# A change to a kernel

A Trainium2 kernel in raw Bass. Each change is traced through the code before it is run; then its result is given, and at the end why.

## The inputs

From the reference program:

~~~python
kernel_name = 'mk_dlrm_tower_d1_rec_r8_4d5736'
~~~

The reference program's inputs, by name, type and shape:

~~~text
dense_ctx: float32 [512, 16]
ids: int32 [512, 32]
tbl_0: float32 [1250, 256]
tbl_1: float32 [1000, 256]
tbl_2: float32 [1000, 256]
tbl_3: float32 [1250, 256]
tbl_4: float32 [1250, 256]
tbl_5: float32 [1000, 256]
tbl_6: float32 [1000, 256]
tbl_7: float32 [12500, 256]
tbl_8: float32 [1000, 256]
tbl_9: float32 [1000, 256]
tbl_10: float32 [1250, 256]
tbl_11: float32 [12500, 256]
tbl_12: float32 [1000, 256]
tbl_13: float32 [1000, 256]
tbl_14: float32 [1250, 256]
tbl_15: float32 [1000, 256]
tbl_16: float32 [1250, 256]
tbl_17: float32 [1250, 256]
tbl_18: float32 [12500, 256]
tbl_19: float32 [1000, 256]
tbl_20: float32 [1000, 256]
tbl_21: float32 [1250, 256]
tbl_22: float32 [1250, 256]
tbl_23: float32 [1000, 256]
tbl_24: float32 [1000, 256]
tbl_25: float32 [1000, 256]
tbl_26: float32 [12500, 256]
tbl_27: float32 [1000, 256]
tbl_28: float32 [12500, 256]
tbl_29: float32 [1250, 256]
tbl_30: float32 [12500, 256]
tbl_31: float32 [1250, 256]
W_top1: float32 [512, 512]
b_top1: float32 [512]
W_top2: float32 [512, 256]
b_top2: float32 [256]
W_top3: float32 [256, 1]
~~~

## The kernel

This version passes the check below.

~~~python
from contextlib import ExitStack
import concourse.bass as bass
from concourse import mybir
P = 128
F = 32
D = 256
B = 512
DENSE = 16
H1, H2 = 512, 256
KD = D // P
FH = 4
HOT_ROWS = 1000
HP, HC = 125, 8
HH = HC // 2
UNIT = 32
FS = P // UNIT
SLOTS = F // FS
PAIRS = SLOTS // 2
TILE = 128
TILES = B // TILE
UNITS = TILE // UNIT
HOT_B = B - TILE
EX = P // F
GROUPS = UNIT // EX
QJ = F // EX
N1, N2 = H1 // P, H2 // P
HI, LO = 0, 1
def dlrm_program(nc, tables, row_ids, row_base, hot_ids, hot_row_number, dense_t, identity,
                 w1, w1_dense, b1, w2, b2, w3, y):
    f32, f32r, i32 = mybir.dt.float32, mybir.dt.float32r, mybir.dt.int32
    ACT = mybir.ActivationFunctionType
    ALU = mybir.AluOpType
    with ExitStack() as ctx:
        def sb(name, shape, dt=f32):
            return ctx.enter_context(nc.sbuf_tensor(name, shape, dt))
        def ps(name, shape):
            return ctx.enter_context(nc.psum_tensor(name, shape, f32))
        def sem(name):
            return ctx.enter_context(nc.semaphore(name))
        ids_sb = sb("ids_sb", [P, TILES * UNITS * SLOTS], i32)
        base_sb = sb("base_sb", [P, TILES * UNITS * SLOTS], i32)
        row_idx = sb("row_idx", [P, TILES * UNITS * SLOTS], i32)
        tile_idx = sb("tile_idx", [P, UNITS * SLOTS], i32)
        hot_ids_sb = sb("hot_ids_sb", [HP, FH, HOT_B], i32)
        hot_row_sb = sb("hot_row_sb", [HP, HC])
        one_hot = sb("one_hot", [HP, 2, HC, HOT_B], f32r)
        hot_table = sb("hot_table", [HP, 2, 2, HC, D], f32r)
        hot_t = sb("hot_t", [P, KD, HOT_B, FH])
        ident = sb("ident", [P, P])
        emb = sb("emb", [P, UNITS * SLOTS, D])
        emb_t = sb("emb_t", [P, 2, 2, KD, UNIT, F], f32r)
        feat = sb("feat", [P, QJ, B])
        dense_sb = sb("dense_sb", [DENSE, B])
        w1_sb = sb("w1_sb", [P, QJ, H1])
        w1_dense_sb = sb("w1_dense_sb", [DENSE, H1])
        w2_sb = sb("w2_sb", [P, N1, H2])
        w3_sb = sb("w3_sb", [P, N2])
        b1_sb = sb("b1_sb", [P, N1])
        b2_sb = sb("b2_sb", [P, N2])
        h1 = sb("h1", [P, N1, TILE])
        h2 = sb("h2", [P, N2, TILE])
        y_sb = sb("y_sb", [1, B])
        def staged(f, half):
            words = HH * D
            place = w1_sb[0:HP, :, :].rearrange("p a b -> p (a b)")
            return place[:, (f % 2 * 2 + half) * words:(f % 2 * 2 + half + 1) * words]
        def hot_part(f, half, part):
            return hot_table[:, f % 2, part, half * HH:(half + 1) * HH, :].rearrange("p k d -> p (k d)")
        tr_ps = [ps(f"tr_ps{i}", [P, KD, UNIT, 2 * FS]) for i in range(2)]
        dots_ps = ps("dots_ps", [P, GROUPS, 2, P])
        top_ps = [ps(f"top_ps{i}", [P, 4, TILE]) for i in range(2)]
        def hot_ps(c):
            return top_ps[c][:, 0:HOT_B // TILE, :].rearrange("p a b -> p (a b)")
        ids_loaded = sem("ids_loaded")
        hot_row_loaded = sem("hot_row_loaded")
        hot_ids_loaded = [sem(f"hot_ids_loaded{f}") for f in range(FH)]
        table_loaded = [[sem(f"table_loaded{f}_{half}") for half in range(2)] for f in range(FH)]
        ident_loaded = sem("ident_loaded")
        weights_loaded = sem("weights_loaded")
        idx_based = sem("idx_based")
        idx_ready = sem("idx_ready")
        units_begun = sem("units_begun")
        gathered = [[sem(f"gathered{u}_{p}") for p in range(PAIRS)] for u in range(UNITS)]
        one_hot_ready = sem("one_hot_ready")
        hi_split = sem("hi_split")
        lo_split = sem("lo_split")
        hot_done = sem("hot_done")
        hot_copied = sem("hot_copied")
        transposed = sem("transposed")
        pair_hi = sem("pair_hi")
        pair_lo = sem("pair_lo")
        hot_hi = sem("hot_hi")
        hot_lo = sem("hot_lo")
        dots_done = sem("dots_done")
        hi_lo_out = sem("hi_lo_out")
        extracted = sem("extracted")
        l1_done = sem("l1_done")
        h1_ready = sem("h1_ready")
        l2_done = sem("l2_done")
        h2_ready = sem("h2_ready")
        l3_done = sem("l3_done")
        y_ready = sem("y_ready")
        y_stored = sem("y_stored")
        WEIGHT_LOADS = 7
        block = ctx.enter_context(nc.Block())
        @block.sync
        def _(sp):
            sp.dma_start(ids_sb[:], row_ids).then_inc(ids_loaded, 16)
            sp.dma_start(base_sb[:], row_base).then_inc(ids_loaded, 16)
            sp.dma_start(ident[:], identity).then_inc(ident_loaded, 16)
            sp.dma_start(hot_row_sb[:], hot_row_number).then_inc(hot_row_loaded, 16)
            for f in range(FH):
                sp.dma_start(hot_ids_sb[:, f, :], hot_ids[f].partition_broadcast(HP)).then_inc(hot_ids_loaded[f], 16)
                if f == 0:
                    sp.wait_ge(transposed, 1)
                if f >= 2:
                    sp.wait_ge(lo_split, 2 * (f - 1))
                first_row = tables.shape[0] - (FH - f) * HOT_ROWS
                table = tables[first_row:first_row + HOT_ROWS, :].rearrange("(p h k) d -> h p (k d)", h=2, k=HH)
                for half in range(2):
                    sp.dma_start(staged(f, half), table[half]).then_inc(table_loaded[f][half], 16)
            sp.dma_start(dense_sb[:], dense_t).then_inc(weights_loaded, 16)
            sp.dma_start(w1_dense_sb[:], w1_dense).then_inc(weights_loaded, 16)
            sp.dma_start(w2_sb[:], w2).then_inc(weights_loaded, 16)
            sp.dma_start(w3_sb[:], w3).then_inc(weights_loaded, 16)
            sp.dma_start(b1_sb[:], b1).then_inc(weights_loaded, 16)
            sp.dma_start(b2_sb[:], b2).then_inc(weights_loaded, 16)
            sp.wait_ge(lo_split, 2 * FH)
            sp.dma_start(w1_sb[:], w1).then_inc(weights_loaded, 16)
            sp.wait_ge(y_ready, TILES)
            sp.dma_start(y, y_sb[:]).then_inc(y_stored, 16)
            sp.wait_ge(y_stored, 16)
        @block.gpsimd
        def _(pool):
            def gather_tile(t, t_first):
                for u in range(UNITS):
                    pool.wait_ge(idx_ready, t * UNITS + u + 1)
                    if not t_first:
                        pool.wait_ge(transposed, ((t - 1) * UNITS + u + 1) * PAIRS)
                    pool.sem_inc(units_begun, 1)
                    for s in range(SLOTS if t_first else SLOTS - 1):
                        slot = u * SLOTS + s
                        nc.gpsimd.indirect_dma_start(
                            emb[:, slot, :], None, tables,
                            bass.IndirectOffsetOnAxis(tile_idx[:, slot:slot + 1], 0),
                        ).then_inc(gathered[u][s // 2], 16)
            gather_tile(0, True)
            with pool.Fori(1, TILES) as t:
                gather_tile(t, False)
        @block.tensor
        def _(pe):
            def select_hot(f, c):
                if c == 0:
                    pe.wait_ge(one_hot_ready, f + 1)
                if f > 0:
                    pe.wait_ge(hot_copied, (f - 1) * KD + c + 1)
                for half in range(2):
                    if c == 0:
                        pe.wait_ge(lo_split, 2 * f + half + 1)
                    for part in (HI, LO):
                        for k in range(half * HH, (half + 1) * HH):
                            last = nc.tensor.matmul(hot_ps(c), hot_table[:, f % 2, part, k, c * P:(c + 1) * P],
                                                    one_hot[:, f % 2, k, :], start=(part == HI and k == 0),
                                                    stop=(part == LO and k == HC - 1))
                last.then_inc(hot_done, 1)
            def transpose_pair(t, u, p, t_first=False):
                if p < PAIRS - 1:
                    pe.wait_ge(gathered[u][p], 32 * t + 32)
                else:
                    pe.wait_ge(gathered[u][p], 16 * t + 32)
                if not (t_first and u == 0 and p < 2):
                    pe.wait_ge(pair_lo, (t * UNITS + u) * PAIRS + p - 1)
                slots = (2 * p, 2 * p + 1) if p < PAIRS - 1 or t_first else (2 * p,)
                for s in slots:
                    for c in range(KD):
                        last = nc.tensor.transpose(tr_ps[p % 2][:, c, :, (s % 2) * FS:(s % 2 + 1) * FS],
                                                   emb[:, u * SLOTS + s, c * P:(c + 1) * P], ident[:])
                last.then_inc(transposed, 1)
            def products(n, u, hot=True):
                pe.wait_ge(pair_lo, (n + 1) * PAIRS)
                if hot:
                    pe.wait_ge(hot_lo, n - UNITS + 1)
                if not (isinstance(n, int) and n == 0):
                    pe.wait_ge(extracted, n)
                for g in range(GROUPS):
                    for c in range(KD):
                        group = emb_t[:, u % 2, :, c, g * EX:(g + 1) * EX, :].rearrange("p a e f -> p a (e f)")
                        last = nc.tensor.matmul(dots_ps[:, g, :, :], group[:, HI, :], group,
                                                start=(c == 0), stop=(c == KD - 1))
                last.then_inc(dots_done, 1)
            def layer1(t, m):
                if m == 0:
                    pe.wait_ge(extracted, (t + 1) * UNITS)
                if m >= 2:
                    pe.wait_ge(h1_ready, t * N1 + m - 1)
                out = top_ps[m % 2][:, m // 2, :]
                for j in range(QJ):
                    nc.tensor.matmul(out, w1_sb[:, j, m * P:(m + 1) * P], feat[:, j, bass.ds(t * TILE, TILE)],
                                     start=(j == 0), stop=False)
                last = nc.tensor.matmul(out, w1_dense_sb[:, m * P:(m + 1) * P], dense_sb[:, bass.ds(t * TILE, TILE)],
                                        start=False, stop=True)
                last.then_inc(l1_done, 1)
            def layer2(t):
                pe.wait_ge(h1_ready, (t + 1) * N1)
                for m in range(N2):
                    for k in range(N1):
                        last = nc.tensor.matmul(top_ps[m % 2][:, 2, :], w2_sb[:, k, m * P:(m + 1) * P],
                                                h1[:, k, :], start=(k == 0), stop=(k == N1 - 1))
                    last.then_inc(l2_done, 1)
            def layer3(t):
                pe.wait_ge(h2_ready, (t + 1) * N2)
                for k in range(N2):
                    last = nc.tensor.matmul(top_ps[0][0:1, 3, :], w3_sb[:, k:k + 1], h2[:, k, :],
                                            start=(k == 0), stop=(k == N2 - 1))
                last.then_inc(l3_done, 1)
            def first_tile():
                for u in range(UNITS):
                    transpose_pair(0, u, 0, True)
                    transpose_pair(0, u, 1, True)
                    if u > 0:
                        products(u - 1, u - 1, False)
                        select_hot(u - 1, 0)
                    transpose_pair(0, u, 2, True)
                    transpose_pair(0, u, 3, True)
                    if u > 0:
                        select_hot(u - 1, 1)
                for c in range(KD):
                    select_hot(FH - 1, c)
            def unit(t, u, hot_before=True):
                transpose_pair(t, u, 0)
                transpose_pair(t, u, 1)
                products(t * UNITS + u - 1, (u - 1) % UNITS, hot_before)
                if u == 1:
                    layer1(t - 1, 0)
                if u == 2:
                    layer1(t - 1, 2)
                if u == 3:
                    layer2(t - 1)
                transpose_pair(t, u, 2)
                transpose_pair(t, u, 3)
                if u == 1:
                    layer1(t - 1, 1)
                if u == 2:
                    layer1(t - 1, 3)
                if u == 3:
                    layer3(t - 1)
            pe.wait_ge(ident_loaded, 16)
            first_tile()
            unit(1, 0, False)
            pe.wait_ge(weights_loaded, WEIGHT_LOADS * 16)
            for u in range(1, UNITS):
                unit(1, u)
            with pe.Fori(2, TILES) as t:
                for u in range(UNITS):
                    unit(t, u)
            products(TILES * UNITS - 1, UNITS - 1)
            for m in range(N1):
                layer1(TILES - 1, m)
            layer2(TILES - 1)
            layer3(TILES - 1)
        def blocks_out(part, t, u, e):
            for q in range(EX):
                src = dots_ps[e * F:(e + 1) * F, :, part, e * F + q * QJ:e * F + (q + 1) * QJ]
                dst = feat[q * F:(q + 1) * F, :, bass.ds(t * TILE + u * UNIT, UNIT)]
                yield dst.rearrange("i j (g e) -> i g j e", e=EX)[:, :, :, e], src
        def pair_copies(part, u, p, t_first):
            n = 2 * FS if p < PAIRS - 1 or t_first else FS
            dst = emb_t[:, u % 2, part, :, :, 2 * p * FS:2 * p * FS + n]
            return dst.rearrange("p c e f -> p (c e) f"), tr_ps[p % 2][:, :, :, 0:n].rearrange("p c e f -> p (c e) f")
        def hot_view(part, u):
            return emb_t[:, u % 2, part, :, :, F - FH:F]
        def hot_unit(t, u):
            return hot_t[:, :, bass.ds((t - 1) * TILE + u * UNIT, UNIT), :]
        @block.scalar
        def _(act):
            def split_table(f):
                for half in range(2):
                    act.wait_ge(table_loaded[f][half], 16)
                    if f >= 2 and half == 0:
                        act.wait_ge(hot_done, (f - 1) * KD)
                    nc.scalar.copy(hot_part(f, half, HI), staged(f, half)).then_inc(hi_split, 1)
            def copy_hot(f, c):
                act.wait_ge(hot_done, f * KD + c + 1)
                nc.scalar.copy(hot_t[:, c, :, f], hot_ps(c)).then_inc(hot_copied, 1)
            def hi_pair(t, u, p, t_first=False):
                act.wait_ge(transposed, (t * UNITS + u) * PAIRS + p + 1)
                dst, src = pair_copies(HI, u, p, t_first)
                nc.scalar.copy(dst, src).then_inc(pair_hi, 1)
            def hi_hot(t, u):
                nc.scalar.copy(hot_view(HI, u), hot_unit(t, u)).then_inc(hot_hi, 1)
            def extract(n, t, u):
                act.wait_ge(dots_done, n + 1)
                for e in range(EX):
                    for dst, src in blocks_out(LO, t, u, e):
                        last = nc.scalar.copy(dst, src)
                    last.then_inc(hi_lo_out, 1)
            def relu1(t, m):
                act.wait_ge(l1_done, t * N1 + m + 1)
                nc.scalar.activation(h1[:, m, :], top_ps[m % 2][:, m // 2, :], ACT.Relu,
                                     bias=b1_sb[:, m:m + 1]).then_inc(h1_ready, 1)
            def relu2(t):
                for m in range(N2):
                    act.wait_ge(l2_done, t * N2 + m + 1)
                    nc.scalar.activation(h2[:, m, :], top_ps[m % 2][:, 2, :], ACT.Relu,
                                         bias=b2_sb[:, m:m + 1]).then_inc(h2_ready, 1)
            def copy_y(t):
                act.wait_ge(l3_done, t + 1)
                nc.scalar.copy(y_sb[:, bass.ds(t * TILE, TILE)], top_ps[0][0:1, 3, :]).then_inc(y_ready, 1)
            def first_tile():
                for u in range(UNITS):
                    hi_pair(0, u, 0, True)
                    hi_pair(0, u, 1, True)
                    if u > 0:
                        extract(u - 1, 0, u - 1)
                        copy_hot(u - 1, 0)
                    else:
                        split_table(0)
                    hi_pair(0, u, 2, True)
                    hi_pair(0, u, 3, True)
                    if u > 0:
                        copy_hot(u - 1, 1)
                    if u < UNITS - 1:
                        split_table(u + 1)
                for c in range(KD):
                    copy_hot(FH - 1, c)
            def unit(t, u):
                hi_pair(t, u, 0)
                hi_pair(t, u, 1)
                hi_hot(t, u)
                extract(t * UNITS + u - 1, t if u > 0 else t - 1, (u - 1) % UNITS)
                if u == 1:
                    relu1(t - 1, 0)
                if u == 2:
                    relu1(t - 1, 2)
                if u == 3:
                    relu2(t - 1)
                hi_pair(t, u, 2)
                hi_pair(t, u, 3)
                if u == 1:
                    relu1(t - 1, 1)
                if u == 2:
                    relu1(t - 1, 3)
                if u == 3:
                    copy_y(t - 1)
            first_tile()
            act.wait_ge(hot_copied, FH * KD)
            act.wait_ge(weights_loaded, WEIGHT_LOADS * 16)
            with act.Fori(1, TILES) as t:
                for u in range(UNITS):
                    unit(t, u)
            extract(TILES * UNITS - 1, TILES - 1, UNITS - 1)
            for m in range(N1):
                relu1(TILES - 1, m)
            relu2(TILES - 1)
            copy_y(TILES - 1)
        @block.vector
        def _(dve):
            def refill_indices(t, u):
                nc.vector.tensor_copy(tile_idx[:, u * SLOTS:(u + 1) * SLOTS],
                                      row_idx[:, bass.ds((t * UNITS + u) * SLOTS, SLOTS)]).then_inc(idx_ready, 1)
            def build_one_hot(f):
                dve.wait_ge(hot_ids_loaded[f], 16)
                if f >= 2:
                    dve.wait_ge(hot_done, (f - 1) * KD)
                for k in range(HC):
                    last = nc.vector.tensor_scalar(one_hot[:, f % 2, k, :], hot_ids_sb[:, f, :],
                                                   hot_row_sb[:, k:k + 1], None, ALU.is_equal)
                last.then_inc(one_hot_ready, 1)
            def split_table(f):
                for half in range(2):
                    dve.wait_ge(hi_split, 2 * f + half + 1)
                    nc.vector.tensor_tensor(hot_part(f, half, LO), staged(f, half),
                                            hot_part(f, half, HI).bitcast(f32), ALU.subtract).then_inc(lo_split, 1)
            def lo_pair(t, u, p, t_first=False):
                dve.wait_ge(pair_hi, (t * UNITS + u) * PAIRS + p + 1)
                dst, src = pair_copies(LO, u, p, t_first)
                hi, _ = pair_copies(HI, u, p, t_first)
                nc.vector.tensor_tensor(dst, src, hi.bitcast(f32), ALU.subtract).then_inc(pair_lo, 1)
            def lo_hot(t, u):
                dve.wait_ge(hot_hi, (t - 1) * UNITS + u + 1)
                nc.vector.tensor_tensor(hot_view(LO, u), hot_unit(t, u), hot_view(HI, u).bitcast(f32),
                                        ALU.subtract).then_inc(hot_lo, 1)
            def extract(n, t, u):
                for e in range(EX):
                    dve.wait_ge(hi_lo_out, n * EX + e + 1)
                    for dst, src in blocks_out(HI, t, u, e):
                        last = nc.vector.scalar_tensor_tensor(out=dst, in0=src, scalar=0.5, in1=dst,
                                                              op0=ALU.mult, op1=ALU.add)
                last.then_inc(extracted, 1)
            def unit(t, u, more):
                lo_pair(t, u, 0)
                lo_pair(t, u, 1)
                lo_hot(t, u)
                extract(t * UNITS + u - 1, t if u > 0 else t - 1, (u - 1) % UNITS)
                lo_pair(t, u, 2)
                lo_pair(t, u, 3)
                if more:
                    refill_indices(t + 1, u)
            def first_tile():
                for u in range(UNITS):
                    lo_pair(0, u, 0, True)
                    lo_pair(0, u, 1, True)
                    if u > 0:
                        extract(u - 1, 0, u - 1)
                    else:
                        split_table(0)
                    lo_pair(0, u, 2, True)
                    lo_pair(0, u, 3, True)
                    refill_indices(1, u)
                    if u < UNITS - 1:
                        split_table(u + 1)
                    if 2 <= u + 1 < FH:
                        build_one_hot(u + 1)
            dve.wait_ge(ids_loaded, 32)
            nc.vector.tensor_tensor(row_idx[:], ids_sb[:], base_sb[:], ALU.add).then_inc(idx_based, 1)
            dve.wait_ge(idx_based, 1)
            for u in range(UNITS):
                refill_indices(0, u)
            dve.wait_ge(hot_row_loaded, 16)
            build_one_hot(0)
            build_one_hot(1)
            first_tile()
            with dve.Fori(1, TILES - 1) as t:
                for u in range(UNITS):
                    unit(t, u, True)
            for u in range(UNITS):
                unit(TILES - 1, u, False)
            extract(TILES * UNITS - 1, TILES - 1, UNITS - 1)
def kernel(**inputs):
    import numpy as np
    import concourse.bacc as bacc
    from concourse.bass_utils import run_bass_kernel_spmd
    tables = [np.asarray(inputs[f"tbl_{f}"]) for f in range(F)]
    hot = [f for f in range(F) if tables[f].shape[0] == HOT_ROWS][:FH]
    order = [f for f in range(F) if f not in hot] + hot
    ids = np.asarray(inputs["ids"])
    row_ids = ids[:, order].reshape(TILES * UNITS, UNIT, SLOTS, FS).transpose(1, 3, 0, 2).reshape(P, -1)
    starts = np.cumsum([0] + [tables[f].shape[0] for f in order[:-1]]).astype(np.int32)
    row_base = np.broadcast_to(starts.reshape(SLOTS, FS).T[None, :, None, :], (UNIT, FS, TILES * UNITS, SLOTS))
    w_top1 = np.asarray(inputs["W_top1"])
    pairs = F * (F - 1) // 2
    slot = np.argsort(order)
    w1 = np.zeros((EX, F, QJ, H1), w_top1.dtype)
    for a, b in (np.triu_indices(F, k=1), np.triu_indices(F, k=1)[::-1]):
        w1[slot[b] // QJ, slot[a], slot[b] % QJ] = w_top1[:pairs]
    def chunks(w, n):
        return np.asarray(w).reshape(n, P, -1).transpose(1, 0, 2)
    arrays = {
        "tables": np.concatenate([tables[f] for f in order], axis=0),
        "row_ids": row_ids,
        "row_base": row_base.reshape(P, -1),
        "hot_ids": ids[TILE:, hot].T,
        "hot_row_number": np.arange(HOT_ROWS, dtype=np.float32).reshape(HP, HC),
        "dense_t": np.asarray(inputs["dense_ctx"]).T,
        "identity": np.eye(P, dtype=np.float32),
        "w1": w1.reshape(P, QJ, H1),
        "w1_dense": w_top1[pairs:],
        "b1": chunks(inputs["b_top1"], N1)[:, :, 0],
        "w2": chunks(inputs["W_top2"], N1),
        "b2": chunks(inputs["b_top2"], N2)[:, :, 0],
        "w3": chunks(inputs["W_top3"], N2)[:, :, 0],
    }
    arrays = {name: np.ascontiguousarray(a) for name, a in arrays.items()}
    nc = bacc.Bacc("TRN2", target_bir_lowering=False, num_devices=1)
    aps = {name: nc.dram_tensor(name, a.shape, mybir.dt.from_np(a.dtype), kind="ExternalInput").ap()
           for name, a in arrays.items()}
    y = nc.dram_tensor("y", (1, B), mybir.dt.float32, kind="ExternalOutput").ap()
    dlrm_program(nc, y=y, **aps)
    result = run_bass_kernel_spmd(nc, [arrays], core_ids=[0])
    return result.results[0]["y"].reshape(B, 1)
~~~

## The check

Each version is built for the chip and then run in the instruction-level simulator with its race detector on. The run must end, and the outputs must be finite and agree with the reference within bounds. A version can fail by a data race, a semaphore race, a deadlock, NaN or inf, wrong values, a read of memory that it has not written, or a refusal by the build. The simulator fills memory that was never written with NaN and refuses most reads of bytes that still belong to an earlier tile.

## Change 1, to the kernel above

~~~diff
--- before.py
+++ after.py
@@ -76,6 +76,7 @@
         hot_ids_loaded = [sem(f"hot_ids_loaded{f}") for f in range(FH)]
         table_loaded = [[sem(f"table_loaded{f}_{half}") for half in range(2)] for f in range(FH)]
         ident_loaded = sem("ident_loaded")
+        biases_loaded = sem("biases_loaded")
         weights_loaded = sem("weights_loaded")
         idx_based = sem("idx_based")
         idx_ready = sem("idx_ready")
@@ -101,32 +102,38 @@
         l3_done = sem("l3_done")
         y_ready = sem("y_ready")
         y_stored = sem("y_stored")
-        WEIGHT_LOADS = 7
+        WEIGHT_LOADS = 4 + QJ
         block = ctx.enter_context(nc.Block())
         @block.sync
         def _(sp):
             sp.dma_start(ids_sb[:], row_ids).then_inc(ids_loaded, 16)
             sp.dma_start(base_sb[:], row_base).then_inc(ids_loaded, 16)
-            sp.dma_start(ident[:], identity).then_inc(ident_loaded, 16)
             sp.dma_start(hot_row_sb[:], hot_row_number).then_inc(hot_row_loaded, 16)
             for f in range(FH):
-                sp.dma_start(hot_ids_sb[:, f, :], hot_ids[f].partition_broadcast(HP)).then_inc(hot_ids_loaded[f], 16)
-                if f == 0:
-                    sp.wait_ge(transposed, 1)
+                if f < 2:
+                    sp.dma_start(hot_ids_sb[:, f, :], hot_ids[f].partition_broadcast(HP)).then_inc(hot_ids_loaded[f], 16)
+            for f in range(FH):
                 if f >= 2:
+                    sp.dma_start(hot_ids_sb[:, f, :], hot_ids[f].partition_broadcast(HP)).then_inc(hot_ids_loaded[f], 16)
                     sp.wait_ge(lo_split, 2 * (f - 1))
                 first_row = tables.shape[0] - (FH - f) * HOT_ROWS
                 table = tables[first_row:first_row + HOT_ROWS, :].rearrange("(p h k) d -> h p (k d)", h=2, k=HH)
                 for half in range(2):
+                    if f > 0:
+                        sp.wait_ge(transposed, (f - 1) * PAIRS + half + 2)
                     sp.dma_start(staged(f, half), table[half]).then_inc(table_loaded[f][half], 16)
+                if f == 0:
+                    sp.dma_start(ident[:], identity).then_inc(ident_loaded, 16)
             sp.dma_start(dense_sb[:], dense_t).then_inc(weights_loaded, 16)
             sp.dma_start(w1_dense_sb[:], w1_dense).then_inc(weights_loaded, 16)
             sp.dma_start(w2_sb[:], w2).then_inc(weights_loaded, 16)
             sp.dma_start(w3_sb[:], w3).then_inc(weights_loaded, 16)
-            sp.dma_start(b1_sb[:], b1).then_inc(weights_loaded, 16)
-            sp.dma_start(b2_sb[:], b2).then_inc(weights_loaded, 16)
+            sp.dma_start(b1_sb[:], b1).then_inc(biases_loaded, 16)
+            sp.dma_start(b2_sb[:], b2).then_inc(biases_loaded, 16)
             sp.wait_ge(lo_split, 2 * FH)
-            sp.dma_start(w1_sb[:], w1).then_inc(weights_loaded, 16)
+            for j in range(QJ):
+                sp.wait_ge(transposed, (UNITS - 1) * PAIRS + j)
+                sp.dma_start(w1_sb[:, j, :], w1[:, j, :]).then_inc(weights_loaded, 16)
             sp.wait_ge(y_ready, TILES)
             sp.dma_start(y, y_sb[:]).then_inc(y_stored, 16)
             sp.wait_ge(y_stored, 16)
@@ -188,7 +195,10 @@
                         last = nc.tensor.matmul(dots_ps[:, g, :, :], group[:, HI, :], group,
                                                 start=(c == 0), stop=(c == KD - 1))
                 last.then_inc(dots_done, 1)
-            def layer1(t, m):
+            def layer1_dense(t, m, start):
+                return nc.tensor.matmul(top_ps[m % 2][:, m // 2, :], w1_dense_sb[:, m * P:(m + 1) * P],
+                                        dense_sb[:, bass.ds(t * TILE, TILE)], start=start, stop=not start)
+            def layer1(t, m, dense_before=False):
                 if m == 0:
                     pe.wait_ge(extracted, (t + 1) * UNITS)
                 if m >= 2:
@@ -197,8 +207,7 @@
                 for j in range(QJ):
                     nc.tensor.matmul(out, w1_sb[:, j, m * P:(m + 1) * P], feat[:, j, bass.ds(t * TILE, TILE)],
                                      start=(j == 0), stop=False)
-                last = nc.tensor.matmul(out, w1_dense_sb[:, m * P:(m + 1) * P], dense_sb[:, bass.ds(t * TILE, TILE)],
-                                        start=False, stop=True)
+                last = layer1_dense(t, m, False)
                 last.then_inc(l1_done, 1)
             def layer2(t):
                 pe.wait_ge(h1_ready, (t + 1) * N1)
@@ -219,13 +228,10 @@
                     transpose_pair(0, u, 1, True)
                     if u > 0:
                         products(u - 1, u - 1, False)
-                        select_hot(u - 1, 0)
+                    select_hot(u, 0)
                     transpose_pair(0, u, 2, True)
                     transpose_pair(0, u, 3, True)
-                    if u > 0:
-                        select_hot(u - 1, 1)
-                for c in range(KD):
-                    select_hot(FH - 1, c)
+                    select_hot(u, 1)
             def unit(t, u, hot_before=True):
                 transpose_pair(t, u, 0)
                 transpose_pair(t, u, 1)
@@ -309,24 +315,24 @@
             def first_tile():
                 for u in range(UNITS):
                     hi_pair(0, u, 0, True)
+                    if u == 0:
+                        split_table(0)
                     hi_pair(0, u, 1, True)
                     if u > 0:
                         extract(u - 1, 0, u - 1)
-                        copy_hot(u - 1, 0)
-                    else:
-                        split_table(0)
+                    copy_hot(u, 0)
                     hi_pair(0, u, 2, True)
                     hi_pair(0, u, 3, True)
-                    if u > 0:
-                        copy_hot(u - 1, 1)
                     if u < UNITS - 1:
                         split_table(u + 1)
-                for c in range(KD):
-                    copy_hot(FH - 1, c)
+                    copy_hot(u, 1)
             def unit(t, u):
                 hi_pair(t, u, 0)
                 hi_pair(t, u, 1)
                 hi_hot(t, u)
+                if u == 0:
+                    hi_pair(t, u, 2)
+                    hi_pair(t, u, 3)
                 extract(t * UNITS + u - 1, t if u > 0 else t - 1, (u - 1) % UNITS)
                 if u == 1:
                     relu1(t - 1, 0)
@@ -334,8 +340,9 @@
                     relu1(t - 1, 2)
                 if u == 3:
                     relu2(t - 1)
-                hi_pair(t, u, 2)
-                hi_pair(t, u, 3)
+                if u > 0:
+                    hi_pair(t, u, 2)
+                    hi_pair(t, u, 3)
                 if u == 1:
                     relu1(t - 1, 1)
                 if u == 2:
@@ -344,7 +351,7 @@
                     copy_y(t - 1)
             first_tile()
             act.wait_ge(hot_copied, FH * KD)
-            act.wait_ge(weights_loaded, WEIGHT_LOADS * 16)
+            act.wait_ge(biases_loaded, 32)
             with act.Fori(1, TILES) as t:
                 for u in range(UNITS):
                     unit(t, u)
@@ -391,26 +398,29 @@
                 lo_pair(t, u, 0)
                 lo_pair(t, u, 1)
                 lo_hot(t, u)
-                extract(t * UNITS + u - 1, t if u > 0 else t - 1, (u - 1) % UNITS)
+                if u > 0:
+                    extract(t * UNITS + u - 1, t, u - 1)
                 lo_pair(t, u, 2)
                 lo_pair(t, u, 3)
+                if u == 0:
+                    extract(t * UNITS - 1, t - 1, UNITS - 1)
                 if more:
                     refill_indices(t + 1, u)
             def first_tile():
                 for u in range(UNITS):
                     lo_pair(0, u, 0, True)
+                    if u == 0:
+                        split_table(0)
                     lo_pair(0, u, 1, True)
                     if u > 0:
                         extract(u - 1, 0, u - 1)
-                    else:
-                        split_table(0)
                     lo_pair(0, u, 2, True)
                     lo_pair(0, u, 3, True)
                     refill_indices(1, u)
                     if u < UNITS - 1:
                         split_table(u + 1)
-                    if 2 <= u + 1 < FH:
-                        build_one_hot(u + 1)
+                    if u + 2 < FH:
+                        build_one_hot(u + 2)
             dve.wait_ge(ids_loaded, 32)
             nc.vector.tensor_tensor(row_idx[:], ids_sb[:], base_sb[:], ALU.add).then_inc(idx_based, 1)
             dve.wait_ge(idx_based, 1)
~~~

### Trace

1. Hunks in order.
- New semaphore `biases_loaded`. `WEIGHT_LOADS` goes from 7 to `4 + QJ` = 12.
- Sync queue: `ident` follows table 0, `hot_ids` 0 and 1 come early, and 2 and 3 just before their tables. Tables 1..3 gain `transposed` waits. Biases go to their own semaphore. `w1` is loaded in 8 slices, each behind a `transposed` wait.
- Tensor: `layer1_dense` is factored out with an unused `dense_before`. `select_hot(u, ...)` replaces `select_hot(u-1, ...)`.
- Scalar: `split_table(0)` comes after pair 0, `copy_hot(u, ...)` replaces u-1, pairs 2,3 precede `extract` when u==0, and the weights wait becomes a biases wait.
- Vector: `split_table(0)` comes after pair 0, the u==0 `extract` moves after pair 3, and `build_one_hot(u + 2)` replaces u+1.

2. Is the sync queue free of a cycle at the start? Tables 0 and `ident` go out with no wait on compute. f=0: no waits. f=1: `transposed` >= 2, then >= 3. The third transpose increment is pair 2 of u=0, behind `select_hot(0,0)`. That needs `one_hot_ready` >= 1 (ids 0 and 1 are loaded early) and `lo_split` 1 and 2. Vector runs `lo_pair(0,0,0)`, `split_table(0)`; Scalar runs `hi_pair(0,0,0)`, `split_table(0)`; both need only table 0 and pair 0. Increment 3 comes.

3. Rest of u=0. Pair 2 waits `pair_lo` >= 1, pair 3 waits >= 2. Scalar after pair 1 does `copy_hot(0,0)` (`hot_done` 1), pairs 2,3, `split_table(1)`, then `copy_hot(0,1)` (`hot_done` 2). Vector after pair 3 does `split_table(1)` (`hi_split` 3,4), then `build_one_hot(2)`, waiting on `hot_ids_loaded[2]` and `hot_done` >= 2. Sync issues ids 2 before `wait_ge(lo_split, 2)`, right after table 1. `select_hot(0,1)` has no wait of its own. All close.

4. u=1. Table 2 needs `lo_split` >= 2 and `transposed` 6, 7. Increment 7 is pair 2 of u=1, after `select_hot(1,0)`: `one_hot_ready` 2, `hot_copied` 1, and `lo_split` 3,4 from table 1. Scalar's `split_table(2)` waits `hot_done` >= 2, already met, then `copy_hot(1,1)` waits 4. `select_hot(1,1)` needs `hot_copied` 2, given by `copy_hot(0,1)`. Vector's `build_one_hot(3)` waits `hot_done` 4 and ids 3, issued after table 2. No loop.

5. u=2 and u=3. Table 3 needs `lo_split` 4 and `transposed` 10, 11; 11 is behind `select_hot(2,0)`, which needs `lo_split` 6 and `one_hot_ready` 3. Table 2 was released at 7. Scalar's `split_table(3)` waits `hot_done` 4. `select_hot(3,0)` needs `lo_split` 8, `one_hot_ready` 4 and `hot_copied` 5, the last from `copy_hot(2,0)`. The order is consistent.

6. Could a buffer be overwritten early? `staged(2, *)` shares words with `staged(0, *)`; `lo_split` >= 2 means both halves were read by Scalar and then Vector. `staged(3, *)` has >= 4. `hot_table` and `one_hot` slot f%2 are rewritten only after `hot_done` >= (f-1)*2, i.e. both groups of f-2. `hot_ps(c)` is rewritten after `hot_copied` (f-1)*2+c+1. Scalar reading `top_ps[1]` beside a Tensor write to `top_ps[0]` touches another bank, which the Trainium skill's PSUM page allows.

7. `w1` slices. All follow `lo_split` >= 8, so the staging bytes are dead, with a completion chain from the table loads through both engines. The waits run 12..19. Increment 19 is pair 2 of `unit(1,0)`, which Tensor runs before `wait_ge(weights_loaded, ...)`. Pair 2 there needs `pair_lo` >= 17, hence Scalar's `unit(1,0)`. Scalar waits only `biases_loaded` 32 and `hot_copied` 8; biases are issued before the `lo_split` 8 wait. Had Scalar still waited for all the weights, this would be a cycle; the split removes it.

8. Count of `weights_loaded`: dense, w1_dense, w2, w3, plus 8 slices = 12, so 192. The sole waiter asks the full total, so partial increments of several DMAs cannot satisfy it early. `biases_loaded`: 2 loads, wait 32, also full. Scalar reads b1 and b2 only after it, and reads no weights.

9. Layer 1: `layer1_dense(t, m, False)` gives `start=False, stop=True`, the same operands as before. `dense_before` is dead.

10. When does layer 1 first write `top_ps[0]` relative to `copy_hot(3,*)`? `products(4, 0)` in `unit(1,1)` waits `hot_lo` >= 1, following `hot_hi`, which Scalar issues after `hot_copied` >= 8. Ordered.

11. Reordered extraction at u==0, t=1 (n=4). Scalar now takes pairs 2,3 before `dots_done` >= 4. Tensor issues `products(3)` before those transposes, waiting on `pair_lo` 16 and `extracted` 3. Vector gave `extracted` 3 in tile 0's last unit. Tensor does not depend on `extract(3)` until `products(4)`, which waits `extracted` >= 4. Vector supplies it at the end of its unit 0. No cycle, and t=2, t=3 have the same relation.

12. `emb_t` reuse: unit 4 writes half 0, last read by `products(2)`. Both Scalar and Vector passed `extract(2)` in the previous unit, so `dots_done` >= 3 holds. Unit 5 writes half 1, read by `products(3)`; `extract(3)` ends unit 4 on both engines. Hot columns 28..31 do not overlap pair 3's 24..27.

13. `tr_ps`: Tensor's `pair_lo` waits are unchanged and Vector still increments in pair order. `dots_ps`: `products(n)` waits `extracted` n, which covers both readers; Scalar and Vector still step quadrant by quadrant through `hi_lo_out`.

14. Vector index expressions: `t * UNITS - 1`, `t - 1` and 3 equal the old u=0 values; for u>0, `t` and `u - 1` do. `refill_indices(t + 1, 0)` now follows the extract, but its tile-index reuse relation is the same: `lo_pair(t,0,3)` before it implies pool's gathers landed.

15. Weighing: the riskiest new accesses are the `w1` slices gated by `transposed` up to 19. They are closed by the Tensor order (`unit(1, 0, False)` before the weights wait) and by `act.wait_ge(biases_loaded, 32)`. No fault was found in ordering, reuse or counts. The version is expected to pass.

Verdict before the run: it passes the check (chance of passing: 93 in 100).

### Result

The version passed the check.

## Why change 1 passed

A near version deadlocked:

~~~text
DeadlockException: Deadlock detected!
simulate(): machine quiescent with 14 timeline(s) still parked — deadlock:
  Core 0: DVE waits for ACT, ACT waits for SP, SP waits for PE, PE waits for DVE.
  The program has branches, so an instruction said to be still to come may never run.
  Core 0: DVE is stuck at I-2189 (TensorTensor, kernel.py:384): pair_hi (Sem141) is 16 and must be >= 17. ACT I-1393 (TensorCopy, kernel.py:293) would add 1, but comes 3 instructions after I-1382, where ACT is stuck; 15 more instructions would add to it.
[cut]
~~~

From that version to this one:

~~~diff
--- before.py
+++ after.py
@@ -77,4 +77,5 @@
         table_loaded = [[sem(f"table_loaded{f}_{half}") for half in range(2)] for f in range(FH)]
         ident_loaded = sem("ident_loaded")
+        biases_loaded = sem("biases_loaded")
         weights_loaded = sem("weights_loaded")
         idx_based = sem("idx_based")
@@ -102,5 +103,5 @@
         y_ready = sem("y_ready")
         y_stored = sem("y_stored")
-        WEIGHT_LOADS = 6 + QJ
+        WEIGHT_LOADS = 4 + QJ
         block = ctx.enter_context(nc.Block())
         @block.sync
@@ -128,6 +129,6 @@
             sp.dma_start(w2_sb[:], w2).then_inc(weights_loaded, 16)
             sp.dma_start(w3_sb[:], w3).then_inc(weights_loaded, 16)
-            sp.dma_start(b1_sb[:], b1).then_inc(weights_loaded, 16)
-            sp.dma_start(b2_sb[:], b2).then_inc(weights_loaded, 16)
+            sp.dma_start(b1_sb[:], b1).then_inc(biases_loaded, 16)
+            sp.dma_start(b2_sb[:], b2).then_inc(biases_loaded, 16)
             sp.wait_ge(lo_split, 2 * FH)
             for j in range(QJ):
@@ -351,5 +352,5 @@
             first_tile()
             act.wait_ge(hot_copied, FH * KD)
-            act.wait_ge(weights_loaded, WEIGHT_LOADS * 16)
+            act.wait_ge(biases_loaded, 32)
             with act.Fori(1, TILES) as t:
                 for u in range(UNITS):
~~~

The easiest place to break was the last `w1` slice. Its wait, `sp.wait_ge(transposed, (UNITS - 1) * PAIRS + j)`, reaches 12 + 7 = 19. Increment 19 is pair 2 of `unit(1, 0, False)`. That pair waits for `pair_lo` >= 17, which needs Scalar to have finished `hi_pair(1, 0, 0)`.

The line that keeps it right is `act.wait_ge(biases_loaded, 32)`. Both bias loads are issued before `sp.wait_ge(lo_split, 2 * FH)`, so they depend on no transpose of tile 1. Tensor waits for all 12 weight loads only after `unit(1, 0, False)`.

In the near version Scalar waited for `WEIGHT_LOADS * 16` = 14 * 16 = 224. By the code only 6 + 7 loads, or 208, could arrive before increment 19. The message shows the ring: DVE waits for ACT, ACT for SP, SP for PE, PE for DVE, with `pair_hi` at 16 and needing 17. ACT's semaphore is not in the printed part of the message; the differing lines make it `weights_loaded`.

The deciding rule comes from the code: a wait must not need an increment that only instructions after it on the same queue can enable.

The trace in hindsight. Step 7 decided it: it named the 19, the `pair_lo` >= 17 behind it, and the cycle that a Scalar wait for all weights would make. The near version's message shows that same ring.

Step 11 is false in "t=1 (n=4)": `extract(t * UNITS + u - 1, ...)` gives n = 3, which its own `dots_done` >= 4 and `extract(3)` fit. Its conclusion stands.

The recounts of the other waits agree with the code: 2 and 3, 6 and 7, 10 and 11, 12 to 19, and 12 * 16 = 192. The pass settles in the simulator the doubts on staging reuse, the moved extractions and `emb_t` halves. A chip run was not run.

To carry over. When a load is held back until another engine makes progress, check that no engine that feeds this progress waits, earlier on its own queue, for a semaphore total that includes the load. Give loads that it needs sooner their own semaphore, and issue them ahead of the gate.
